# A change to a kernel

A Trainium2 kernel in raw Bass. Each change is traced through the code before it is run; then its result is given, and at the end why.

## The inputs

From the reference program:

~~~python
kernel_name = 'mk_conv_preact_d1_conv_nchw256_8faacb'
_drawn_inputs = setup_inputs
def setup_inputs(seed: int = 0):
    np.random.seed(seed)
    _w = jnp.asarray
    def _rec_inputs():
        import jax
        import jax.numpy as jnp
        _gk = jax.random.key(seed)
        x = -0.0003929 + 0.9999 * jax.random.normal(jax.random.fold_in(_gk, 1), (16, 256, 64, 64), jnp.float32)
        return x
    x = _rec_inputs()
    def _L0_conv_setup():
        import jax, jax.numpy as jnp
        import numpy as np
        EPS = 1e-05
        BN_EPS = 1e-05
        key = jax.random.key(seed)
        ks = jax.random.split(key, 7)
        B, C, H, W = (16, 256, 64, 64)
        return {'x': jax.random.normal(ks[0], (B, C, H, W), dtype=jnp.float32), 'w_qkv': jax.random.normal(ks[1], (3 * C, C), dtype=jnp.float32) * C ** (-0.5), 'w_proj': jax.random.normal(ks[2], (C, C), dtype=jnp.float32) * C ** (-0.5), 'bn_gamma': jax.random.uniform(ks[3], (C,), dtype=jnp.float32, minval=0.5, maxval=1.5), 'bn_beta': jax.random.normal(ks[4], (C,), dtype=jnp.float32) * 0.1, 'bn_mean': jax.random.normal(ks[5], (C,), dtype=jnp.float32) * 0.1, 'bn_var': jax.random.uniform(ks[6], (C,), dtype=jnp.float32, minval=0.5, maxval=1.5)}
    _L0_conv_all = _L0_conv_setup()
    _L0_conv_in = {k: v for k, v in _L0_conv_all.items() if k in ('w_qkv', 'w_proj', 'bn_gamma', 'bn_beta', 'bn_mean', 'bn_var', )}
    del _L0_conv_all
    return {
        "x": x,
        "L0_conv_w_qkv": _L0_conv_in["w_qkv"],
        "L0_conv_w_proj": _L0_conv_in["w_proj"],
        "L0_conv_bn_gamma": _L0_conv_in["bn_gamma"],
        "L0_conv_bn_beta": _L0_conv_in["bn_beta"],
        "L0_conv_bn_mean": _L0_conv_in["bn_mean"],
        "L0_conv_bn_var": _L0_conv_in["bn_var"],
    }
def setup_inputs(seed=0):
    import zlib
    import numpy as np
    out = dict(_drawn_inputs(seed))
    spreads = {}
    factors = {'L0_conv_w_qkv': 3.001, 'L0_conv_w_proj': 3.057, 'L0_conv_bn_var': 3.514}
    for name, (base, spread) in spreads.items():
        noise = np.random.default_rng([zlib.crc32(name.encode()), seed]).standard_normal(out[name].shape)
        drawn = base * np.exp(spread * noise) if base else spread * noise
        out[name] = jnp.asarray(drawn.astype(out[name].dtype))
    for name, factor in factors.items():
        out[name] = (out[name] * factor).astype(out[name].dtype)
    return out
~~~

## The kernel

This version passes the check below.

~~~python
import concourse.bass as bass
import numpy as np
from concourse import mybir
from contextlib import ExitStack
F32 = mybir.dt.float32
F16 = mybir.dt.float16
ALU = mybir.AluOpType
ACT = mybir.ActivationFunctionType
AX = mybir.AxisListType.X
P = 128
GROUPS = 32
GN_EPS = 1e-5
BN_EPS = 1e-5
ATT_EPS = 1e-5
TINY = 1e-30
def attention_program(nc, x, w_qkv, w_proj, gamma, beta, bn_mean, bn_var, out):
    B, C, HH, WW = x.shape
    N = HH * WW
    H = C // P
    PER = C // GROUPS
    CH = 512
    NCH = N // CH
    CB = CH // P
    P1 = P + 1
    TP = P + 16
    KAPPA = 1.0 / N
    LIFT = 2.0 ** 15
    NC = NCH * B
    QLAG = NCH + 1
    OLAG = NCH + 3
    LEAD = OLAG
    XR = 3 * NCH
    SR = 12
    LOADS = 8
    xd = x.rearrange("b (h p) y z -> b p h (y z)", p=P)
    od = out.rearrange("b (h p) y z -> b p h (y z)", p=P)
    wqkv_d = w_qkv.rearrange("(h p j) i -> p h (j i)", p=P, j=3)
    wproj_d = w_proj.rearrange("(h p) i -> p h i", p=P)
    ctx = ExitStack()
    with ctx:
        def sb(name, shape, dt=F32):
            return ctx.enter_context(nc.sbuf_tensor(name, shape, dt))
        def sem(name):
            return ctx.enter_context(nc.semaphore(name))
        xs = sb("xs", [P, XR, H, CH])
        xsp = sb("xsp", [P, SR, 2, H, CH], F16)
        xn = sb("xn", [P, H, CH])
        xt = sb("xt", [P, 2, 2, H, CB, TP], F16)
        khi = sb("khi", [P, 2, 2, C], F16)
        klo = sb("klo", [P, 2, 2, C], F16)
        late = sb("late", [P, 16 * C])
        qs = late[:, 0:8 * C].bitcast(F16).rearrange("p (s l h n c) -> p s l h n c", s=2, l=2, h=H, n=CB)
        qt = late[:, 8 * C:16 * C].bitcast(F16).rearrange("p (s l h n) -> p s l h n", s=2, l=2, h=H)
        w3 = late[:, 0:6 * C].rearrange("p (h c) -> p h c", h=H)
        wnk = late[:, 6 * C:8 * C].rearrange("p (h c) -> p h c", h=H)
        wp = late[:, 8 * C:10 * C].rearrange("p (h c) -> p h c", h=H)
        wpt = late[:, 10 * C:12 * C].rearrange("p (h c) -> p h c", h=H)
        pv = late[:, 12 * C:14 * C].rearrange("p (h c) -> p h c", h=H)
        den = sb("den", [P, 2, 2])
        lifted = sb("lifted", [P, 2, 2])
        rden = sb("rden", [P, 2, 2])
        kx = sb("kx", [P, H, H, P])
        kxt = sb("kxt", [P, H, C])
        mt = sb("mt", [P, 2, H, 2, C], F16)
        wnq = sb("wnq", [P, H, C])
        wqs = sb("wqs", [P, H, C])
        wq = sb("wq", [P, 2, 2, H, C], F16)
        wkh = sb("wkh", [P, H, C], F16)
        wkl = sb("wkl", [P, H, C], F16)
        pvt = sb("pvt", [P, H, C])
        ident = sb("ident", [P, P])
        ksum = sb("ksum", [P, H])
        rks = sb("rks", [P, H])
        ksr = sb("ksr", [P, H])
        bn = sb("bn", [P, 4, H])
        rmax = sb("rmax", [P, 2, H])
        rinv = sb("rinv", [P, 2, H])
        pmax = sb("pmax", [P, H])
        pinv = sb("pinv", [P, H])
        rr = sb("rr", [P, H])
        rrm = sb("rrm", [P, 1])
        rall = sb("rall", [P, 1])
        rallc = sb("rallc", [P, 1])
        rallinv = sb("rallinv", [P, 1])
        rho = sb("rho", [P, H])
        deps = sb("deps", [P, 1])
        bs = sb("bs", [P, 8, H])
        oscale = sb("oscale", [P, H])
        obias = sb("obias", [P, H])
        bst = sb("bst", [P, H, NCH, 6])
        cst = sb("cst", [P, 32])
        cst_t = sb("cst_t", [P, 32])
        gsum = sb("gsum", [P, 32 // PER])
        gexp = sb("gexp", [P, 2, 32])
        gdev = sb("gdev", [P, 32])
        gsq = sb("gsq", [P, 32])
        gsum2 = sb("gsum2", [P, 32 // PER])
        gback = sb("gback", [P, 2, 32])
        gvar = sb("gvar", [P, H])
        gstd = sb("gstd", [P, H])
        nr = sb("nr", [P, 4, H])
        gneg = sb("gneg", [P, 2, H])
        grstd = sb("grstd", [P, 2, H])
        ps = ctx.enter_context(nc.psum_tensor("ps", [P, 8, 512], F32))
        def ps_sum(h):
            return ps[:, h, 0:H * P1].rearrange("p (g c) -> p g c", g=H)
        def ps_k(unit):
            return ps[:, 2 + unit % 2, :].rearrange("p (n c) -> p n c", n=2)
        def ps_q(unit):
            return ps[:, 4 + unit % 2, :].rearrange("p (n c) -> p n c", n=2)
        def ps_two(bank):
            return ps[:, bank, :].rearrange("p (g c) -> p g c", g=H)
        s_w3 = sem("s_w3")
        s_wp = sem("s_wp")
        s_w = sem("s_w")
        s_id = sem("s_id")
        s_ones = sem("s_ones")
        s_wmax = sem("s_wmax")
        s_wabs = sem("s_wabs")
        s_wt = sem("s_wt")
        s_wthi = sem("s_wthi")
        s_wtlo = sem("s_wtlo")
        s_pv = sem("s_pv")
        s_pvn = sem("s_pvn")
        s_rrm = sem("s_rrm")
        s_rall = sem("s_rall")
        s_bnv = sem("s_bnv")
        s_bnsqrt = sem("s_bnsqrt")
        s_consts = sem("s_consts")
        s_set = sem("s_set")
        s_load = [sem(f"s_load{k}") for k in range(LOADS)]
        s_store = sem("s_store")
        s_bst = sem("s_bst")
        s_stat = sem("s_stat")
        s_gvar = sem("s_gvar")
        s_gstd = sem("s_gstd")
        s_norm = sem("s_norm")
        s_xn = sem("s_xn")
        s_xhi = sem("s_xhi")
        s_xlo = sem("s_xlo")
        s_xt = [sem(f"s_xt{k}") for k in range(2)]
        s_k = sem("s_k")
        s_khi = sem("s_khi")
        s_klo = sem("s_klo")
        s_sum = sem("s_sum")
        s_ksum = sem("s_ksum")
        s_rks = sem("s_rks")
        s_kx0 = sem("s_kx0")
        s_kx1 = sem("s_kx1")
        s_wqs = sem("s_wqs")
        s_kxT = sem("s_kxT")
        s_kxt = sem("s_kxt")
        s_wqT = sem("s_wqT")
        s_wqh = sem("s_wqh")
        s_wql = sem("s_wql")
        s_m = sem("s_m")
        s_mhi = sem("s_mhi")
        s_mlo = sem("s_mlo")
        s_q = sem("s_q")
        s_relu = sem("s_relu")
        s_lift = sem("s_lift")
        s_rden = sem("s_rden")
        s_qhi = sem("s_qhi")
        s_qlo = sem("s_qlo")
        s_qt = [sem(f"s_qt{k}") for k in range(2)]
        s_o = sem("s_o")
        s_xb = sem("s_xb")
        s_out = sem("s_out")
        SMALL_LOADS = 4
        block = ctx.enter_context(nc.Block())
        @block.sync
        def _(sp):
            def load(g):
                b, j = divmod(g, NCH)
                if g >= XR:
                    sp.wait_ge(s_store, 16 * (g - XR + 1))
                if g >= LOADS:
                    sp.wait_ge(s_load[g % LOADS], 16 * (g // LOADS))
                sp.dma_start(xs[:, g % XR], xd[b, :, :, bass.ds(j * CH, CH)]).then_inc(s_load[g % LOADS], 16)
            def store(g):
                b, j = divmod(g, NCH)
                sp.wait_ge(s_out, H * (g + 1))
                if g:
                    sp.wait_ge(s_store, 16 * g)
                sp.dma_start(od[b, :, :, bass.ds(j * CH, CH)], xs[:, g % XR]).then_inc(s_store, 16)
            def turn_x(g):
                sp.wait_ge(s_xlo, g + 1)
                if g >= 2:
                    sp.wait_ge(s_sum, 2 * (g - 1))
                else:
                    sp.wait_ge(s_ones, g + 1)
                sp.dma_start_transpose(xt[:, g % 2].rearrange("p l h n c -> p (l h n) c")[:, :, 0:P],
                                       xsp[:, g % SR].rearrange("p l h c -> p (l h c)")
                                       ).then_inc(s_xt[g % 2], 16)
            def turn_q(g):
                sp.wait_ge(s_qlo, 2 * (g + 1))
                if g >= 2:
                    sp.wait_ge(s_o, H * (g - 1))
                sp.dma_start_transpose(qt[:, g % 2].rearrange("p l h (n c) -> p (l h n) c", c=P),
                                       qs[:, g % 2].rearrange("p l h n c -> p (l h n c)")
                                       ).then_inc(s_qt[g % 2], 16)
            sp.dma_start(w3[:, :, :], wqkv_d).then_inc(s_w3, 16)
            for g in range(LEAD):
                load(g)
            turn_x(0)
            for s in range(NC + OLAG + 1):
                if s + LEAD < NC:
                    load(s + LEAD)
                if 0 <= s - OLAG - 1 < NC:
                    store(s - OLAG - 1)
                if 0 <= s - QLAG - 1 < NC:
                    turn_q(s - QLAG - 1)
                if s + 1 < NC:
                    turn_x(s + 1)
            sp.wait_ge(s_store, 16 * NC)
        @block.gpsimd
        def _(pool):
            nc.gpsimd.memset(ident[:, :], 0.0).then_inc(s_id, 1)
            pool.wait_ge(s_id, 1)
            nc.gpsimd.affine_select(out=ident[:, :], in_=ident[:, :], compare_op=ALU.not_equal, fill=1.0,
                                    base=0, pattern=[[-1, P]], channel_multiplier=1).then_inc(s_id, 1)
            pool.wait_ge(s_rrm, 1)
            nc.gpsimd.partition_all_reduce(rall[:, :], rrm[:, :], P, bass.bass_isa.ReduceOp.max
                                           ).then_inc(s_rall, 1)
            def normalise(g):
                b = g // NCH
                pool.wait_ge(s_norm, b + 1)
                if g:
                    pool.wait_ge(s_xlo, g)
                for h in range(H):
                    nc.gpsimd.tensor_scalar(xn[:, h, :], xs[:, g % XR, h, :], gneg[:, b % 2, h:h + 1],
                                            grstd[:, b % 2, h:h + 1], ALU.add, ALU.mult).then_inc(s_xn, 1)
            def split_lo(g):
                pool.wait_ge(s_xhi, g + 1)
                nc.gpsimd.tensor_tensor(xsp[:, g % SR, 1], xn[:, :, :], xsp[:, g % SR, 0], ALU.subtract
                                        ).then_inc(s_xlo, 1)
            for g in range(NC):
                normalise(g)
                split_lo(g)
        @block.scalar
        def _(act):
            A = nc.scalar
            act.dma_start(wp[:, :, :], wproj_d).then_inc(s_wp, 16)
            for n, v in enumerate((gamma, beta, bn_mean, bn_var)):
                act.dma_start(bn[:, n, :], v.rearrange("(h p) -> p h", p=P),
                              allow_slow_non_contiguous=True).then_inc(s_w, 16)
            for n, dst in enumerate((wkh, wpt)):
                act.wait_ge(s_wt, n + 1)
                A.copy(dst[:, :, :], ps_two(4 + n)).then_inc(s_wthi, 1)
            act.wait_ge(s_bnv, 1)
            A.activation(bs[:, 1, :], bs[:, 0, :], ACT.Sqrt).then_inc(s_bnsqrt, 1)
            def group_std(b):
                act.wait_ge(s_gvar, b + 1)
                A.activation(gstd[:, :], gvar[:, :], ACT.Sqrt).then_inc(s_gstd, 1)
            def split_hi(g):
                act.wait_ge(s_xn, H * (g + 1))
                if g >= SR:
                    act.wait_ge(s_q, 2 * (g - SR + 1))
                A.copy(xsp[:, g % SR, 0], xn[:, :, :]).then_inc(s_xhi, 1)
            def k_hi(u):
                act.wait_ge(s_k, u + 1)
                if u >= 2:
                    act.wait_ge(s_sum, u - 1)
                A.activation(khi[:, u % 2], ps_k(u), ACT.Relu).then_inc(s_khi, 1)
            def add_bias(g):
                for h in range(H):
                    A.activation(xs[:, g % XR, h, :], xs[:, g % XR, h, :], ACT.Identity,
                                 bias=obias[:, h:h + 1], scale=1.0).then_inc(s_xb, 1)
            def q_relu(u):
                act.wait_ge(s_q, u + 1)
                for n in range(2):
                    A.activation(ps_q(u)[:, n, :], ps_q(u)[:, n, :], ACT.Relu,
                                 accum_out=den[:, u % 2, n:n + 1]).then_inc(s_relu, 1)
            def q_hi(u):
                g, i = divmod(u, 2)
                act.wait_ge(s_rden, u + 1)
                if i == 0 and g >= 2:
                    act.wait_ge(s_qt[g % 2], 16 * (g // 2))
                for n in range(2):
                    last = A.activation(qs[:, g % 2, 0, :, 2 * i + n, :],
                                        ps_q(u)[:, n, :].rearrange("p (h c) -> p h c", h=H), ACT.Copy,
                                        scale=rden[:, i, n:n + 1])
                last.then_inc(s_qhi, 1)
            def sums_out(b):
                act.wait_ge(s_sum, 2 * NCH * (b + 1))
                act.wait_ge(s_rks, b + 1)
                A.activation(kx[:, 0], ps_sum(0)[:, :, 0:P], ACT.Copy, scale=rks[:, 0:1]).then_inc(s_kx0, 1)
            def queries_weights(b):
                act.wait_ge(s_wqT, b + 1)
                A.copy(wq[:, b % 2, 0], ps_two(4)).then_inc(s_wqh, 1)
            def product_hi(b):
                act.wait_ge(s_m, b + 1)
                A.copy(mt[:, b % 2, :, 0, :], ps_two(7)).then_inc(s_mhi, 1)
            group_std(0)
            split_hi(0)
            for s in range(NC + OLAG):
                for i in range(2):
                    u = 2 * s + i
                    uq = 2 * (s - QLAG) + i
                    if 0 <= uq - 1 < 2 * NC:
                        q_hi(uq - 1)
                    if u < 2 * NC:
                        k_hi(u)
                    if s and s % NCH == 0 and s <= NC:
                        if i == 0:
                            sums_out(s // NCH - 1)
                        else:
                            queries_weights(s // NCH - 1)
                    if s > 1 and s % NCH == 1 and s <= NC + 1 and i == 1:
                        product_hi(s // NCH - 1)
                    if i == 0 and s + 1 < NC:
                        split_hi(s + 1)
                    if s == 0 and i == 0:
                        act.wait_ge(s_wt, 3)
                        A.copy(pvt[:, :, :], ps_two(7)).then_inc(s_wthi, 1)
                    if i == 1 and 0 <= s - 2 < NC:
                        if s == 2:
                            act.wait_ge(s_consts, 1)
                        add_bias(s - 2)
                    if i == 1 and s % NCH == NCH - 2 and s + 2 < NC:
                        group_std(s // NCH + 1)
                    if 0 <= uq < 2 * NC:
                        q_relu(uq)
        @block.vector
        def _(dve):
            V = nc.vector
            set_up = [0]
            def step(ins):
                set_up[0] += 1
                ins.then_inc(s_set, 1)
                dve.wait_ge(s_set, set_up[0])
            for n in range(2):
                V.memset(xt[:, n].rearrange("p l h n c -> p (l h n) c")[:, :, P:P1], 1.0).then_inc(s_ones, 1)
            def weights_scale():
                def largest():
                    dve.wait_ge(s_w3, 16)
                    for h in range(H):
                        V.tensor_reduce(rmax[:, :, h], w3[:, h, 0:2 * C].rearrange("p (j i) -> p j i", j=2),
                                        AX, ALU.max, apply_absolute_value=True).then_inc(s_wmax, 1)
                def floored():
                    dve.wait_ge(s_wmax, H)
                    V.tensor_scalar_max(rmax[:, :, :], rmax[:, :, :], TINY).then_inc(s_wmax, 1)
                def inverted():
                    dve.wait_ge(s_wmax, H + 1)
                    V.reciprocal(rinv[:, :, :], rmax[:, :, :]).then_inc(s_wmax, 1)
                    V.tensor_tensor(rr[:, :], rmax[:, 0, :], rmax[:, 1, :], ALU.mult).then_inc(s_wmax, 1)
                def scaled():
                    dve.wait_ge(s_wmax, H + 3)
                    for j, dst in ((1, wnk), (0, wnq)):
                        for h in range(H):
                            V.tensor_scalar(dst[:, h, :], w3[:, h, j * C:(j + 1) * C], rinv[:, j, h:h + 1],
                                            None, ALU.mult).then_inc(s_wabs, 1)
                    V.tensor_reduce(rrm[:, :], rr[:, :], AX, ALU.max).then_inc(s_rrm, 1)
                return largest, floored, inverted, scaled
            def batch_variance():
                dve.wait_ge(s_w, 16 * SMALL_LOADS)
                V.tensor_scalar(bs[:, 0, :], bn[:, 3, :], BN_EPS, None, ALU.add).then_inc(s_bnv, 1)
            def keys_weights():
                dve.wait_ge(s_wthi, 1)
                V.tensor_tensor(wkl[:, :, :], ps_two(4), wkh[:, :, :], ALU.subtract).then_inc(s_wtlo, 1)
            def projection():
                dve.wait_ge(s_pv, 1)
                step(V.tensor_reduce(pmax[:, :], ps_two(6), AX, ALU.max, apply_absolute_value=True))
                step(V.tensor_scalar_max(pmax[:, :], pmax[:, :], TINY))
                step(V.reciprocal(pinv[:, :], pmax[:, :]))
                for h in range(H):
                    V.tensor_scalar(pv[:, h, :], ps_two(6)[:, h, :], pinv[:, h:h + 1], None,
                                    ALU.mult).then_inc(s_pvn, 1)
            def vectors():
                dve.wait_ge(s_bnsqrt, 1)
                step(V.reciprocal(bs[:, 2, :], bs[:, 1, :]))
                newton(V, step, bs[:, 2, :], bs[:, 0, :], bs[:, 3, :], bs[:, 4, :], bs[:, 5, :])
                step(V.tensor_tensor(bs[:, 6, :], bs[:, 5, :], bn[:, 0, :], ALU.mult))
                step(V.tensor_tensor(bs[:, 7, :], bs[:, 6, :], bn[:, 2, :], ALU.mult))
                step(V.tensor_tensor(obias[:, :], bn[:, 1, :], bs[:, 7, :], ALU.subtract))
                step(V.tensor_scalar(oscale[:, :], bs[:, 6, :], 1.0 / LIFT, None, ALU.mult))
                step(V.tensor_tensor(oscale[:, :], oscale[:, :], pmax[:, :], ALU.mult))
                dve.wait_ge(s_rall, 1)
                step(V.tensor_scalar_max(rallc[:, :], rall[:, :], TINY))
                step(V.reciprocal(rallinv[:, :], rallc[:, :]))
                step(V.tensor_scalar(rho[:, :], rr[:, :], rallinv[:, 0:1], KAPPA, ALU.mult, ALU.mult))
                V.tensor_scalar(deps[:, :], rallinv[:, :], ATT_EPS * KAPPA, None, ALU.mult).then_inc(s_consts, 1)
                dve.wait_ge(s_consts, 1)
            def channel_stats(g):
                dve.wait_ge(s_load[g % LOADS], 16 * (g // LOADS + 1))
                for h in range(H):
                    V.bn_stats(bst[:, h, g % NCH, :], xs[:, g % XR, h, :]).then_inc(s_bst, 1)
            STAT_STEPS = 17
            def group_stats(b):
                done = [0]
                def step(ins, read_next=True):
                    done[0] += 1
                    ins.then_inc(s_stat, 1)
                    if read_next:
                        dve.wait_ge(s_stat, STAT_STEPS * b + done[0])
                def first():
                    dve.wait_ge(s_bst, H * NCH * (b + 1))
                    step(V.memset(cst[:, 2 * H:], 0.0), False)
                    for h in range(H):
                        step(V.bn_aggr(cst[:, 2 * h:2 * h + 2], bst[:, h, :, :].rearrange("p n s -> p (n s)")),
                             h == H - 1)
                    step(V.transpose(cst_t[:, :], cst[:, :]))
                    groups = "p (g e) -> p g e"
                    step(V.reduce_sum(gsum[:, :], cst_t[:, :].rearrange(groups, e=PER), AX))
                    step(V.tensor_scalar(gexp[:, 0, :].rearrange(groups, e=PER),
                                         gsum[:, :].unsqueeze(2).to_broadcast([P, 32 // PER, PER]),
                                         1.0 / PER, None, ALU.mult))
                def second():
                    groups = "p (g e) -> p g e"
                    step(V.tensor_tensor(gdev[:, :], cst_t[:, :], gexp[:, 0, :], ALU.subtract))
                    step(V.tensor_tensor(gsq[:, :], gdev[:, :], gdev[:, :], ALU.mult))
                    step(V.reduce_sum(gsum2[:, :], gsq[:, :].rearrange(groups, e=PER), AX))
                    step(V.tensor_scalar(gexp[:, 1, :].rearrange(groups, e=PER),
                                         gsum2[:, :].unsqueeze(2).to_broadcast([P, 32 // PER, PER]),
                                         1.0 / PER, None, ALU.mult))
                    step(V.transpose(gback[:, :, :].rearrange("p s c -> p (s c)"),
                                     gexp[:, :, :].rearrange("p s c -> p (s c)")))
                    step(V.tensor_scalar(gneg[:, b % 2, :], gback[:, 0, 0:2 * H:2], -1.0, None, ALU.mult))
                    V.scalar_tensor_tensor(gvar[:, :], gback[:, 0, 1:2 * H:2], GN_EPS, gback[:, 1, 0:2 * H:2],
                                           ALU.add, ALU.add).then_inc(s_gvar, 1)
                def third():
                    dve.wait_ge(s_gstd, b + 1)
                    step(V.reciprocal(nr[:, 0, :], gstd[:, :]))
                    newton(V, step, nr[:, 0, :], gvar[:, :], nr[:, 1, :], nr[:, 2, :], grstd[:, b % 2, :])
                    assert done[0] == STAT_STEPS
                    dve.sem_inc(s_norm, 1)
                return first, second, third
            def k_lo(u):
                dve.wait_ge(s_khi, u + 1)
                V.scalar_tensor_tensor(klo[:, u % 2], ps_k(u), 0.0, khi[:, u % 2],
                                       ALU.max, ALU.subtract).then_inc(s_klo, 1)
            def denominators(u):
                dve.wait_ge(s_relu, 2 * (u + 1))
                V.tensor_scalar(lifted[:, u % 2, :], den[:, u % 2, :], deps[:, 0:1], 1.0 / LIFT,
                                ALU.add, ALU.mult).then_inc(s_lift, 1)
                dve.wait_ge(s_lift, u + 1)
                V.reciprocal(rden[:, u % 2, :], lifted[:, u % 2, :]).then_inc(s_rden, 1)
            def q_lo(u):
                g, i = divmod(u, 2)
                dve.wait_ge(s_qhi, u + 1)
                for n in range(2):
                    last = V.scalar_tensor_tensor(qs[:, g % 2, 1, :, 2 * i + n, :],
                                                  ps_q(u)[:, n, :].rearrange("p (h c) -> p h c", h=H),
                                                  rden[:, i, n:n + 1], qs[:, g % 2, 0, :, 2 * i + n, :],
                                                  ALU.mult, ALU.subtract)
                last.then_inc(s_qlo, 1)
            def finish(u):
                g, h = divmod(u, 2)
                dve.wait_ge(s_o, u + 1)
                dve.wait_ge(s_xb, u + 1)
                V.scalar_tensor_tensor(xs[:, g % XR, h, :], ps[:, 6 + h, :], oscale[:, h:h + 1],
                                       xs[:, g % XR, h, :], ALU.mult, ALU.add).then_inc(s_out, 1)
            def sums_out(b):
                dve.wait_ge(s_sum, 2 * NCH * (b + 1))
                V.tensor_scalar_max(ksum[:, :], ps[:, 0:H, P], TINY).then_inc(s_ksum, 1)
                dve.wait_ge(s_ksum, 2 * b + 1)
                V.reciprocal(rks[:, :], ksum[:, :]).then_inc(s_rks, 1)
                V.tensor_tensor(ksr[:, :], ksum[:, :], rho[:, :], ALU.mult).then_inc(s_ksum, 1)
                dve.wait_ge(s_rks, b + 1)
                V.tensor_scalar(kx[:, 1], ps_sum(1)[:, :, 0:P], rks[:, 1:2], None, ALU.mult).then_inc(s_kx1, 1)
                dve.wait_ge(s_ksum, 2 * b + 2)
                for h in range(H):
                    V.tensor_scalar(wqs[:, h, :], wnq[:, h, :], ksr[:, h:h + 1], None,
                                    ALU.mult).then_inc(s_wqs, 1)
            def turned(b):
                dve.wait_ge(s_kxT, b + 1)
                V.tensor_copy(kxt[:, :, :], ps_two(6)).then_inc(s_kxt, 1)
                dve.wait_ge(s_wqh, b + 1)
                V.tensor_tensor(wq[:, b % 2, 1], ps_two(4), wq[:, b % 2, 0], ALU.subtract).then_inc(s_wql, 1)
            def product_lo(b):
                dve.wait_ge(s_mhi, b + 1)
                V.tensor_tensor(mt[:, b % 2, :, 1, :], ps_two(7), mt[:, b % 2, :, 0, :], ALU.subtract
                                ).then_inc(s_mlo, 1)
            between = list(weights_scale())
            between.pop(0)()
            for g in range(NCH):
                channel_stats(g)
                if between:
                    between.pop(0)()
                if g == NCH // 2:
                    batch_variance()
                if g == NCH // 2 + 1:
                    keys_weights()
            for stage in group_stats(0):
                stage()
            projection()
            stages = []
            for s in range(NC + OLAG + 1):
                for i in range(2):
                    u = 2 * s + i
                    uq = 2 * (s - QLAG) + i - 1
                    uo = 2 * (s - OLAG) + i - 1
                    if 0 <= uq < 2 * NC:
                        denominators(uq)
                    if 0 <= uo < 2 * NC:
                        finish(uo)
                    if u < 2 * NC:
                        k_lo(u)
                    if 0 <= uq < 2 * NC:
                        q_lo(uq)
                    if s == 0 and i == 0:
                        vectors()
                        channel_stats(NCH)
                    if s == 0 and i == 1:
                        channel_stats(NCH + 1)
                    if s and s % NCH == 0 and s <= NC:
                        if i == 0:
                            sums_out(s // NCH - 1)
                        else:
                            turned(s // NCH - 1)
                    if s > 1 and s % NCH == 1 and s <= NC + 1 and i == 1:
                        product_lo(s // NCH - 1)
                    if i == 0 and s + LEAD - 1 < NC:
                        channel_stats(s + LEAD - 1)
                    if i == 1 and s % NCH == NCH - 3 and s + 3 < NC:
                        stages = list(group_stats(s // NCH + 1))
                    if stages:
                        stages.pop(0)()
        @block.tensor
        def _(pe):
            T = nc.tensor
            def halves(src):
                return src.rearrange("p h (g c) -> p h g c", g=H)
            def turn(bank, src):
                for g in range(H):
                    for h in range(H):
                        last = T.transpose(ps_two(bank)[:, g, h * P:(h + 1) * P], src[:, h, g, :], ident[:, :])
                return last
            def keys(u):
                g, i = divmod(u, 2)
                if i == 0:
                    pe.wait_ge(s_xlo, g + 1)
                if u >= 2:
                    pe.wait_ge(s_klo, u - 1)
                x_hi, x_lo = xsp[:, g % SR, 0], xsp[:, g % SR, 1]
                for n in range(2):
                    at = slice((2 * i + n) * P, (2 * i + n + 1) * P)
                    k_out = ps_k(u)[:, n, :]
                    for h in range(H):
                        T.matmul(k_out, x_hi[:, h, at], wkh[:, h, :], start=(h == 0), stop=False)
                        T.matmul(k_out, x_hi[:, h, at], wkl[:, h, :], start=False, stop=False)
                        last = T.matmul(k_out, x_lo[:, h, at], wkh[:, h, :], start=False, stop=(h == H - 1))
                last.then_inc(s_k, 1)
            def sums(u):
                g, i = divmod(u, 2)
                b, j = divmod(g, NCH)
                first, final = j == 0 and i == 0, j == NCH - 1 and i == 1
                if first and b:
                    pe.wait_ge(s_kx0, b)
                    pe.wait_ge(s_kx1, b)
                if i == 0:
                    pe.wait_ge(s_xt[g % 2], 16 * (g // 2 + 1))
                pe.wait_ge(s_klo, u + 1)
                for n in range(2):
                    ones = xt[:, g % 2, 0, :, 2 * i + n, 0:P1]
                    lo = xt[:, g % 2, 1, :, 2 * i + n, 0:P]
                    for h in range(H):
                        kh, kl = khi[:, i, n, h * P:(h + 1) * P], klo[:, i, n, h * P:(h + 1) * P]
                        T.matmul(ps_sum(h), kh, ones, start=(first and n == 0), stop=False)
                        T.matmul(ps_sum(h)[:, :, 0:P], kh, lo, start=False, stop=False)
                        last = T.matmul(ps_sum(h), kl, ones, start=False, stop=(final and n == 1))
                last.then_inc(s_sum, 1)
            def queries(u):
                g, i = divmod(u, 2)
                b, j = divmod(g, NCH)
                if j == 0 and i == 0:
                    pe.wait_ge(s_wql, b + 1)
                if u >= 2:
                    pe.wait_ge(s_qlo, u - 1)
                x_hi, x_lo = xsp[:, g % SR, 0], xsp[:, g % SR, 1]
                for n in range(2):
                    at = slice((2 * i + n) * P, (2 * i + n + 1) * P)
                    q_out = ps_q(u)[:, n, :]
                    for h in range(H):
                        T.matmul(q_out, x_hi[:, h, at], wq[:, b % 2, 0, h, :], start=(h == 0), stop=False)
                        T.matmul(q_out, x_hi[:, h, at], wq[:, b % 2, 1, h, :], start=False, stop=False)
                        last = T.matmul(q_out, x_lo[:, h, at], wq[:, b % 2, 0, h, :], start=False, stop=(h == H - 1))
                last.then_inc(s_q, 1)
            def outputs(u):
                g, i = divmod(u, 2)
                b, j = divmod(g, NCH)
                if j == 0 and i == 0:
                    pe.wait_ge(s_mlo, b + 1)
                if i == 0:
                    pe.wait_ge(s_qt[g % 2], 16 * (g // 2 + 1))
                if u >= 2:
                    pe.wait_ge(s_out, u - 1)
                at = slice(i * P, (i + 1) * P)
                for h in range(H):
                    q_high, q_low = qt[:, g % 2, 0, h, :], qt[:, g % 2, 1, h, :]
                    T.matmul(ps[:, 6 + i, :], mt[:, b % 2, h, 0, at], q_high, start=(h == 0), stop=False)
                    T.matmul(ps[:, 6 + i, :], mt[:, b % 2, h, 0, at], q_low, start=False, stop=False)
                    last = T.matmul(ps[:, 6 + i, :], mt[:, b % 2, h, 1, at], q_high, start=False, stop=(h == H - 1))
                last.then_inc(s_o, 1)
            def turn_sums(b):
                pe.wait_ge(s_kx0, b + 1)
                pe.wait_ge(s_kx1, b + 1)
                if b:
                    pe.wait_ge(s_out, 2 * (NCH * (b + 1) - OLAG) + 1)
                turn(6, kx[:, :, :, :]).then_inc(s_kxT, 1)
                pe.wait_ge(s_wqs, H * (b + 1))
                if b:
                    pe.wait_ge(s_qlo, 2 * (NCH * (b + 1) - QLAG) + 1)
                turn(4, halves(wqs)).then_inc(s_wqT, 1)
            def product(b):
                pe.wait_ge(s_kxt, b + 1)
                if b == 0:
                    pe.wait_ge(s_wthi, 3)
                else:
                    pe.wait_ge(s_out, 2 * (NCH * (b + 1) - OLAG + 1))
                for h in range(H):
                    for g in range(H):
                        last = T.matmul(ps_two(7)[:, h, :], kxt[:, g, h * P:(h + 1) * P], pvt[:, g, :],
                                        start=(g == 0), stop=(g == H - 1))
                last.then_inc(s_m, 1)
            pe.wait_ge(s_id, 2)
            pe.wait_ge(s_wabs, 2)
            turn(4, halves(wnk)).then_inc(s_wt, 1)
            pe.wait_ge(s_wp, 16)
            turn(5, halves(wp)).then_inc(s_wt, 1)
            pe.wait_ge(s_wthi, 2)
            for h in range(H):
                for g in range(H):
                    last = T.matmul(ps_two(6)[:, h, :], wpt[:, g, h * P:(h + 1) * P],
                                    w3[:, g, 2 * C:3 * C], start=(g == 0), stop=(g == H - 1))
            last.then_inc(s_pv, 1)
            pe.wait_ge(s_wtlo, 1)
            for s in range(NC + OLAG):
                for i in range(2):
                    u = 2 * s + i
                    if u < 2 * NC:
                        keys(u)
                    if 0 <= u - 1 < 2 * NC:
                        sums(u - 1)
                    if s == 0 and i == 0:
                        pe.wait_ge(s_pvn, 2)
                        turn(7, halves(pv)).then_inc(s_wt, 1)
                    if s and s % NCH == 0 and s <= NC and i == 1:
                        turn_sums(s // NCH - 1)
                    if s > 1 and s % NCH == 1 and s <= NC + 1 and i == 0:
                        product(s // NCH - 1)
                    if 0 <= s - QLAG < NC:
                        queries(2 * (s - QLAG) + i)
                    if 0 <= s - OLAG < NC:
                        if s % NCH == 1 and i == 0:
                            pe.wait_ge(s_kxt, min(s // NCH, B))
                        if s % NCH == 1 and i == 1:
                            pe.wait_ge(s_mlo, min(s // NCH, B))
                        outputs(2 * (s - OLAG) + i)
def newton(V, step, r, v, t1, t2, res):
    step(V.tensor_tensor(t1, r, r, ALU.mult))
    step(V.tensor_tensor(t2, t1, v, ALU.mult))
    step(V.tensor_scalar(t1, t2, -0.5, 1.5, ALU.mult, ALU.add))
    step(V.tensor_tensor(res, r, t1, ALU.mult))
_INS = ["x", "L0_conv_w_qkv", "L0_conv_w_proj", "L0_conv_bn_gamma", "L0_conv_bn_beta", "L0_conv_bn_mean",
        "L0_conv_bn_var"]
def kernel(**inputs):
    import concourse.bacc as bacc
    from concourse.bass_utils import run_bass_kernel_spmd
    nc = bacc.Bacc("TRN2", target_bir_lowering=False, num_devices=1)
    arrays, args = {}, []
    for name in _INS:
        a = np.ascontiguousarray(inputs[name])
        arrays[f"in_{name}"] = a
        args.append(nc.dram_tensor(f"in_{name}", a.shape, mybir.dt.from_np(a.dtype), kind="ExternalInput").ap())
    out = nc.dram_tensor("out_0", arrays["in_x"].shape, F32, kind="ExternalOutput").ap()
    attention_program(nc, *args, out)
    r = run_bass_kernel_spmd(nc, [arrays], core_ids=[0])
    return r.results[0]["out_0"]
~~~

## The check

Each version is built for the chip and then run in the instruction-level simulator with its race detector on. The run must end, and the outputs must be finite and agree with the reference within bounds. A version can fail by a data race, a semaphore race, a deadlock, NaN or inf, wrong values, a read of memory that it has not written, or a refusal by the build. The simulator fills memory that was never written with NaN and refuses most reads of bytes that still belong to an earlier tile.

## Change 1, to the kernel above

~~~diff
--- before.py
+++ after.py
@@ -26,9 +26,9 @@
     KAPPA = 1.0 / N
     LIFT = 2.0 ** 15
     NC = NCH * B
-    QLAG = NCH + 1
-    OLAG = NCH + 3
-    LEAD = OLAG
+    QLAG = NCH + 2
+    OLAG = NCH + 4
+    LEAD = NCH + 3
     XR = 3 * NCH
     SR = 12
     LOADS = 8
@@ -204,14 +204,14 @@
                 load(g)
             turn_x(0)
             for s in range(NC + OLAG + 1):
-                if s + LEAD < NC:
-                    load(s + LEAD)
                 if 0 <= s - OLAG - 1 < NC:
                     store(s - OLAG - 1)
                 if 0 <= s - QLAG - 1 < NC:
                     turn_q(s - QLAG - 1)
                 if s + 1 < NC:
                     turn_x(s + 1)
+                if s + LEAD < NC:
+                    load(s + LEAD)
             sp.wait_ge(s_store, 16 * NC)
         @block.gpsimd
         def _(pool):
@@ -301,12 +301,10 @@
                         q_hi(uq - 1)
                     if u < 2 * NC:
                         k_hi(u)
-                    if s and s % NCH == 0 and s <= NC:
-                        if i == 0:
-                            sums_out(s // NCH - 1)
-                        else:
-                            queries_weights(s // NCH - 1)
-                    if s > 1 and s % NCH == 1 and s <= NC + 1 and i == 1:
+                    if s and s % NCH == 0 and s <= NC and i == 0:
+                        sums_out(s // NCH - 1)
+                    if s > 1 and s % NCH == 1 and s <= NC + 1 and i == 0:
+                        queries_weights(s // NCH - 1)
                         product_hi(s // NCH - 1)
                     if i == 0 and s + 1 < NC:
                         split_hi(s + 1)
@@ -503,14 +501,12 @@
                         channel_stats(NCH)
                     if s == 0 and i == 1:
                         channel_stats(NCH + 1)
-                    if s and s % NCH == 0 and s <= NC:
-                        if i == 0:
-                            sums_out(s // NCH - 1)
-                        else:
-                            turned(s // NCH - 1)
-                    if s > 1 and s % NCH == 1 and s <= NC + 1 and i == 1:
+                    if s and s % NCH == 0 and s <= NC and i == 0:
+                        sums_out(s // NCH - 1)
+                    if s > 1 and s % NCH == 1 and s <= NC + 1 and i == 0:
+                        turned(s // NCH - 1)
                         product_lo(s // NCH - 1)
-                    if i == 0 and s + LEAD - 1 < NC:
+                    if i == 1 and s + LEAD - 1 < NC:
                         channel_stats(s + LEAD - 1)
                     if i == 1 and s % NCH == NCH - 3 and s + 3 < NC:
                         stages = list(group_stats(s // NCH + 1))
@@ -635,18 +631,17 @@
                     if s == 0 and i == 0:
                         pe.wait_ge(s_pvn, 2)
                         turn(7, halves(pv)).then_inc(s_wt, 1)
-                    if s and s % NCH == 0 and s <= NC and i == 1:
-                        turn_sums(s // NCH - 1)
                     if s > 1 and s % NCH == 1 and s <= NC + 1 and i == 0:
+                        pe.wait_ge(s_wql, s // NCH)
                         product(s // NCH - 1)
                     if 0 <= s - QLAG < NC:
                         queries(2 * (s - QLAG) + i)
                     if 0 <= s - OLAG < NC:
-                        if s % NCH == 1 and i == 0:
-                            pe.wait_ge(s_kxt, min(s // NCH, B))
                         if s % NCH == 1 and i == 1:
                             pe.wait_ge(s_mlo, min(s // NCH, B))
                         outputs(2 * (s - OLAG) + i)
+                    if s and s % NCH == 0 and s <= NC and i == 1:
+                        turn_sums(s // NCH - 1)
 def newton(V, step, r, v, t1, t2, res):
     step(V.tensor_tensor(t1, r, r, ALU.mult))
     step(V.tensor_tensor(t2, t1, v, ALU.mult))
~~~

### Trace

1. The diff, hunk by hunk.
- Constants: QLAG 9 to 10, OLAG 11 to 12; LEAD stays 11. With NCH = 8 and B = 16, NC = 128; XR = 24, SR = 12.
- SP: `load(s + LEAD)` moves after `store`, `turn_q` and `turn_x`. Touches xs slots, s_store, s_load.
- ACT: `queries_weights` moves from step 8(b+1), i=1, to the next step, i=0, followed by `product_hi` (formerly i=1). Touches banks 4 and 7, wq, mt.
- DVE: `turned` and `product_lo` move the same way; `channel_stats` moves from i=0 to i=1. Touches banks 6, 4, 7, kxt, bst.
- PE: `turn_sums` moves to the end of step 8(b+1), i=1; `pe.wait_ge(s_wql, s // NCH)` is added before `product`; the s_kxt wait before `outputs` goes. Touches banks 4, 6, 7.

2. xs ring. At step s, SP issues `load(s+11)`, which waits for `16 * (s+11-24+1)`, the store of chunk s-13. `store(s - OLAG - 1)` is store(s-13), issued earlier in the same iteration. At s=13: store(0), then load(24) waits for s_store ≥ 16. Had the load stayed first, it would have waited for a store behind it on its own queue; the move removes that. The slot is rewritten only after the full count of 16, which the Trainium skill's DMA page gives as the proof that all data landed. Stores are chained by `sp.wait_ge(s_store, 16 * g)`, so counts do not mix.

3. Can SP's new stall close a cycle? store(s-13) needs s_out ≥ 2(s-12), finish(2(s-13)+1). DVE runs uo = 2(s-12)+i-1, reaching that at step s, i=0, from outputs of PE step s-1. DVE step s wants load(s+10), from SP step s-1. turn_q(s-11) wants q_lo(2(s-11)+1), also DVE step s, i=0. turn_x(s+1) wants sums(2s-1), PE step s, i=0, and split s+1, ACT step s, i=0. Nothing points forward.

4. Statistics. DVE covers chunks 0..7 in set-up, 8 and 9 in step 0, then 10 at s=0, i=1, so the order is contiguous. `group_stats(1)` starts at s=5, i=1 and needs s_bst ≥ 32, through chunk 15; channel_stats(15) stands just before it in that iteration. Chunk 16 overwrites bst at s=6, after `step` waited for bn_aggr. group_std(1) on ACT at s=6, i=1 uses gvar from DVE stage two at s=6, i=0. The third stage follows channel_stats(16), whose load is issued by SP step 5.

5. xsp ring, 12 slots. ACT step s runs split_hi(s+1), waiting for s_q ≥ 2(s-10), that is queries(2(s-11)+1). With QLAG 10 these run at PE step s-1, i=1. One step of slack is left. At s=11: split_hi(12) waits for s_q ≥ 2, from PE step 10. PE needs split 12 only at its step 12. The transpose reading the old slot is covered because `sums` waited for s_xt before those queries on PE.

6. Bank 6. Take s=16, b=1. outputs(8), i=0, writes bank 6; outputs(9) writes bank 7; then turn_sums(1) waits for s_out ≥ 2(16-12)+1 = 9, finish(8), which read bank 6. DVE runs finish(8) at step 16, i=1 and no longer waits for kxT before leaving that step. At s=17, i=0, `turned(1)` copies bank 6 to kxt. Next writer: outputs(10) at PE step 17, i=0. Does the removed s_kxt wait expose it? `product(1)` begins with `pe.wait_ge(s_kxt, b + 1)` and precedes outputs in the same PE stream. At s=137 no product runs, but its removed wait wanted only 16, already met at s=129.

7. Bank 4. At s=16, queries(12) writes bank 4 and queries(13) bank 5; turn(4) waits for s_qlo ≥ 2(16-10)+1 = 13, q_lo(12), the last bank-4 reader. DVE runs it at step 16, i=1, after ACT's q_hi(12) at the same point. At s=17, queries(14) would overwrite bank 4. The readers of the turned weights are ACT's copy to wq hi and DVE's subtraction; the latter waits for s_wqh and raises s_wql. PE now waits for s_wql ≥ 2 before product and queries. Both readers are therefore finished.

8. Bank 7. At s=17, product(1) waits for s_out ≥ 2(16-12+1) = 10, finish(9), the last bank-7 read, placed at DVE step 17, i=0, before `turned`. ACT reads bank 7 after s_m, DVE after s_mhi, and outputs(11) at i=1 waits for s_mlo ≥ 2. The PSUM page of the Trainium skill makes any two engines in one bank and quadrant a collision; these waits separate all three engines. For b=0 at s=9 no outputs have begun, and s_wthi ≥ 3 covers the pvt copy; s_pvn covered bank 6.

9. Does the chain at s=17, i=0 lock up? PE: keys(34), sums(33), wait s_wql=2. ACT: q_hi(13) needs rden(13), whose queries(13) preceded turn_sums; k_hi(34) needs keys(34), already issued; then queries_weights needs s_wqT=2 from step 16. DVE: denominators(13), finish(9), k_lo(34), q_lo(13), turned, all fed by work issued before PE's wait. s_wqh, then s_wql, release PE; product gives s_m, ACT gives s_mhi, DVE gives s_mlo. split_hi(18) follows product_hi on ACT, yet PE's path to product does not use chunk 18. turn_sums itself needs s_wqs from DVE step 16, i=0. The chain is acyclic.

10. Buffers across batches. wq[b%2] is written at step 8b+9; batch b-2's queries ended at step 8b+1, and batch b's start at 8b+10 behind s_wql ≥ b+1. mt[b%2]: batch b-2's outputs ended at step 8b+3, ahead of product(b) on in-order PE; batch b's start at 8b+12. kxt is rewritten after product_lo of the previous batch, hence after its product matmuls. kx and wqs are rewritten after ACT and DVE have seen s_wqT, directly or through s_wqh.

11. q ring: q_hi of chunk g, ACT step g+10, i=1, waits for turn_q(g-2), SP step g+9, which needs q_lo at DVE step g+9 and outputs(g-4) at PE step g+8. qs and qt overlay the set-up weights, but their first writes come a step later than before, behind the same waits.

12. Ends. ACT covers s to 139: q_hi(255) at s=138. DVE reaches finish(255) at s=140; SP stores chunk 127 at s=140; PE outputs chunk 127 at s=139. product(15), turned(15) and the wait s_wql ≥ 16 meet at s=129. At s=1 the guard `s > 1` keeps all three engines out.

13. Weighing: no count comes up short. The riskiest new access is queries at step 8k+1 writing bank 4 just after the turned weights are read there; `pe.wait_ge(s_wql, s // NCH)` closes it, and product's s_kxt wait replaces the removed one on bank 6. Arithmetic and operands are unaltered. The forecast is a pass.

Verdict before the run: it passes the check (chance of passing: 91 in 100).

### Result

The version passed the check. It also gave the right result on a Trainium2 chip.

## Why change 1 passed

A near version failed with a data race:

~~~text
PsumBankConflict: PSUM bank conflict (core 0): Activation READ(ps) and the earlier PE WRITE(ps) both use PSUM bank 7, partitions 0-31, and nothing orders them: the earlier instruction is PE instruction #1156 and engine Activation is only synchronized with PE instructions through #1138.
Prior Instruction I-11214 :  PE Matmult out=[dt.float32@ps_set+3584:[[4096, 128], [1, 512]]] in=[dt.float16@late_set+6656:[[8192, 128], [1, 512]], dt.float16@mt_set+896:[[2048, 128], [1, 128]]] start_tensor_calc=False stop_tensor_calc=True tile_size=(128, 128) tile_position=(0, 0)  update:S[s_o]++1
[cut]
~~~

From that version to this one:

~~~diff
--- before.py
+++ after.py
@@ -304,9 +304,7 @@
                     if s and s % NCH == 0 and s <= NC and i == 0:
                         sums_out(s // NCH - 1)
-                    if s > 1 and s % NCH == 1 and s <= NC + 1:
-                        if i == 0:
-                            queries_weights(s // NCH - 1)
-                        else:
-                            product_hi(s // NCH - 1)
+                    if s > 1 and s % NCH == 1 and s <= NC + 1 and i == 0:
+                        queries_weights(s // NCH - 1)
+                        product_hi(s // NCH - 1)
                     if i == 0 and s + 1 < NC:
                         split_hi(s + 1)
@@ -506,9 +504,7 @@
                     if s and s % NCH == 0 and s <= NC and i == 0:
                         sums_out(s // NCH - 1)
-                    if s > 1 and s % NCH == 1 and s <= NC + 1:
-                        if i == 0:
-                            turned(s // NCH - 1)
-                        else:
-                            product_lo(s // NCH - 1)
+                    if s > 1 and s % NCH == 1 and s <= NC + 1 and i == 0:
+                        turned(s // NCH - 1)
+                        product_lo(s // NCH - 1)
                     if i == 1 and s + LEAD - 1 < NC:
                         channel_stats(s + LEAD - 1)
@@ -636,13 +632,11 @@
                         pe.wait_ge(s_pvn, 2)
                         turn(7, halves(pv)).then_inc(s_wt, 1)
-                    if s > 1 and s % NCH == 1 and s <= NC + 1:
-                        if i == 0:
-                            pe.wait_ge(s_wql, s // NCH)
-                        else:
-                            product(s // NCH - 1)
+                    if s > 1 and s % NCH == 1 and s <= NC + 1 and i == 0:
+                        pe.wait_ge(s_wql, s // NCH)
+                        product(s // NCH - 1)
                     if 0 <= s - QLAG < NC:
                         queries(2 * (s - QLAG) + i)
                     if 0 <= s - OLAG < NC:
-                        if s % NCH == 2 and i == 1:
+                        if s % NCH == 1 and i == 1:
                             pe.wait_ge(s_mlo, min(s // NCH, B))
                         outputs(2 * (s - OLAG) + i)
~~~

The tightest place is bank 7 at step 8k+1. There `product` writes `ps_two(7)`, ACT reads it in `product_hi` and DVE in `product_lo`, and `outputs` with i=1 then writes `ps[:, 6 + i, :]`, also bank 7. `if s % NCH == 1 and i == 1: pe.wait_ge(s_mlo, min(s // NCH, B))` stands directly before that write. s_mlo rises after DVE's read, and DVE's read follows ACT's through s_mhi, so both reads are over.

The near version ran `product` at i=1 of step 8k+1, but took the s_mlo wait at `s % NCH == 2`. The `outputs` just behind `product` was therefore unguarded.

The message fits. Offset 3584 is 7 × 512, so bank 7, and the update is s_o, which `outputs` raises. `mt_set+896` is 512 + 256 + 128: slot 0, h=1, low half, i=1. `late_set+6656` is qt slot 1, h=1. That fits chunk 5, at step 17. From #1138 to #1156 is 18 instructions, the 12 matmuls of `queries` plus the 6 of `outputs`. Counting the matmuls and transposes of the PE stream from its start also makes the last matmul of `product(1)` number 1138 and the last of `outputs(11)` number 1156, so the ACT read is `product_hi(1)`.

The rule comes from the message and the PSUM page: two engines must not touch one bank and quadrant unordered.

The trace in hindsight. The forecast was right. Step 8 decided it: it names `product`, both readers and `outputs(11)` on bank 7, and closes them with s_mlo ≥ 2, the wait that the near version put one step too late. Step 13 ranks bank 4 as the riskiest place, while the near version broke on bank 7, which step 8 had already closed. The pass agrees with the acyclic chain of step 9 and the move of the load in step 2; a version with the load left first was not run.

To carry over. When a PSUM producer and its readers move to another loop step, check that the wait for the last reader moves too, and stands on the matmul queue before the next write to that bank, even when that write belongs to another stage.
